# A change to a kernel

A Trainium2 kernel in raw Bass. Each change is traced through the code before it is run; then its result is given, and at the end why.

## The inputs

From the reference program:

~~~python
kernel_name = 'mk_metaformer_d1_conv_nhwc512_r4_e845f2'
~~~

The reference program's inputs, by name, type and shape:

~~~text
x: float32 [4, 32, 32, 128]
L0_conv_qkv_w: float32 [384, 128]
L0_conv_qkv_b: float32 [384]
L0_conv_proj_w: float32 [128, 128]
L0_conv_proj_b: float32 [128]
L0_ffn_gate_w: float32 [8, 128]
L0_ffn_gate_b: float32 [8]
L0_ffn_sw1: float32 [2, 512, 128]
L0_ffn_sb1: float32 [2, 512]
L0_ffn_sw2: float32 [2, 128, 512]
L0_ffn_sb2: float32 [2, 128]
L0_ffn_rw1: float32 [8, 512, 128]
L0_ffn_rb1: float32 [8, 512]
L0_ffn_rw2: float32 [8, 128, 512]
L0_ffn_rb2: float32 [8, 128]
~~~

## The kernel

This version passes the check below. Parts that the changes do not touch are left out, as marked.

~~~python
from contextlib import ExitStack
import numpy as np
import concourse.bass as bass
from concourse import mybir
F32 = mybir.dt.float32
F32R = mybir.dt.float32r
BF16 = mybir.dt.bfloat16
U32 = mybir.dt.uint32
I32 = mybir.dt.int32
ALU = mybir.AluOpType
ACT = mybir.ActivationFunctionType
AX = mybir.AxisListType
P = 128
C = 128
TOKENS = 4096
TILE = 512
TILES = TOKENS // TILE
SUBS = TILE // P
WIN = 64
SEQS = TILE // WIN
HEADS, HD = 16, 8
SCALE = HD ** -0.5
HPR = 4
UNITS = 4
SHARED, ROUTED, TOPK = 2, 8, 2
# ... lines 26 to 28 left out
MIN_NORMAL = 1.1754944e-38
ROW = C + 2 * ROUTED
REGION = TOKENS
# ... lines 32 to 38 stand in the diff
CHUNKS = A_CHUNKS + SLOTS * FC
# ... lines 40 to 46 stand in the diff
    at, out = 0, {}
    for name, n in cols.items():
        out[name] = slice(at, at + n)
        at += n
    return out, at
CONST_AT, CONST_N = offsets(CONST_COLS)
BIAS_AT, BIAS_N = offsets(BIAS_COLS)
def on(t):
    return 0 <= t < TILES
# ... lines 56 to 69 left out
def misc_bank_order():
# ... lines 71 to 86 left out
    out += [("zT", TILES + j) for j in range(SLOTS)]
# ... lines 88 to 91 left out
def build(nc, d):
    M_RING, RING = 3, 6
    X_RING, X2_RING = 4, 4
# ... lines 95 to 101 stand in the diff
        def psum(name, shape):
            return ctx.enter_context(nc.psum_tensor(name, shape, F32))
        def sem(name):
            return ctx.enter_context(nc.semaphore(name))
        scores_ps = psum("scores_ps", [P, 1024])
        tr_ps = psum("tr_ps", [P, TILE])
        misc_ps = psum("misc_ps", [P, TILE])
# ... lines 109 to 111 left out
        const, biases = sb("const", [P, CONST_N]), sb("biases", [P, BIAS_N])
        wqkv = sb("wqkv", [P, QKV_BLOCKS * P])
        gate_w = sb("gate_w", [P, ROUTED])
        gate_b = sb("gate_b", [P, SUBS * ROUTED])
        proj_b = sb("proj_b", [P, C])
        half_neg = sb("half_neg", [P, SUBS])
# ... lines 118 to 124 stand in the diff
        raw = [sb(f"raw{i}", [P, TILE]) for i in range(2)]
        stage = [sb(f"stage{i}", [P, 2, TILE], F32R) for i in range(2)]
        x_in = [sb(f"x_in{i}", [P, TILE]) for i in range(X_RING)]
# ... lines 128 to 136 left out
        xs, zrow = ([k_masked[i][:].rearrange("p s h m -> p (s h m)")[:, TILE * n:TILE * (n + 1)].rearrange(
            "p (s c) -> p s c", s=SUBS) for i in range(2)] for n in range(2))
        v_spread = [sb(f"v_spread{i}", [P, SEQS * (HEADS // 2) * 32 + 32]) for i in range(2)]
        smax = sb("smax", [P, UNITS, 16])
        probs = [sb(f"probs{i}", [P, 1024]) for i in range(UNITS)]
        probsT = [sb(f"probsT{i}", [P, 4, P]) for i in range(2)]
# ... lines 143 to 148 stand in the diff
        pairdiff = sb("pairdiff", [P, SUBS, ROUTED, ROUTED])
        beats = sb("beats", [P, SUBS, ROUTED, ROUTED])
# ... lines 151 to 157 stand in the diff
        ones8 = sb("ones8", [P, ROUTED])
        ntiles, ends = sb("ntiles", [P, ROUTED]), sb("ends", [P, ROUTED])
        past, past_ends = sb("past", [P, SLOTS, ROUTED]), sb("past_ends", [P, SLOTS, ROUTED])
        slot_e, slot_begin, slot_rel = (sb(n, [P, SLOTS]) for n in ("slot_e", "slot_begin", "slot_rel"))
        table = sb("table", [P, 2, SLOTS], I32)
# ... lines 163 to 169 left out
        base = [sb(f"base{i}", [P, TILE]) for i in range(2)]
        meta = [sb(f"meta{i}", [P, SUBS, 2]) for i in range(META_RING)]
        constants_in, pool_fills = sem("constants_in"), sem("pool_fills")
        tri_ready, b2_ready = sem("tri_ready"), sem("b2_ready")
        vb_ready, proj_b_ready = sem("vb_ready"), sem("proj_b_ready")
# ... lines 175 to 182 stand in the diff
        s1_written, xnT_ready, v_ready = sem("s1_written"), sem("xnT_ready"), sem("v_ready")
        misc_written, attn_ready, x2_ready = sem("misc_written"), sem("attn_ready"), sem("x2_ready")
        logits_ready, posb_ready, above_ready = sem("logits_ready"), sem("posb_ready"), sem("above_ready")
        rotated, q_ready, k_ready, k_masked_ready = sem("rotated"), sem("q_ready"), sem("k_ready"), sem("k_masked_ready")
        scores_half, scores_done = sem("scores_half"), sem("scores_done")
        max_done, shifted_ready, probs_ready = sem("max_done"), sem("shifted_ready"), sem("probs_ready")
        transposed, probsT_ready, rinvT_ready = sem("transposed"), sem("probsT_ready"), sem("rinvT_ready")
        stats2_done, mv2_done, rstd2_step = sem("stats2_done"), sem("mv2_done"), sem("rstd2_step")
# ... lines 191 to 197 stand in the diff
        up_done, gelu_done, hi_ready, lo_ready = sem("up_done"), sem("gelu_done"), sem("hi_ready"), sem("lo_ready")
        down_done, z_evicted, base_ready = sem("down_done"), sem("z_evicted"), sem("base_ready")
        base_stored = [sem(f"base_stored{i}") for i in range(2)]
        w_loaded = [sem(f"w_loaded{i}") for i in range(W_RING)]
# ... lines 202 to 208 stand in the diff
        ones_spread = const[:, CONST_AT["onesspread"]]
        ebase = const[:, CONST_AT["ebase"]]
# ... lines 211 to 216 stand in the diff
            if value > 0:
                eng.wait_ge(sem, value)
        def weights(g, down, low):
# ... lines 220 to 242 left out
        def misc_released(name, t):
            if name == "zT":
                return (base_ready, t + 1) if t < TILES else (zrow_ready, t - TILES + 1)
            if name[0] == "V":
                return attn_ready, t * UNITS + int(name[1]) + 1
# ... lines 248 to 251 left out
        def _(sp):
            sp.dma_start(x_in[0][:], d["x"][0]).then_inc(x_loaded[0], 16)
            sp.dma_start(const[:], d["const"]).then_inc(constants_in, 16)
            sp.dma_start(wqkv[:], d["wqkv"]).then_inc(constants_in, 16)
            sp.dma_start(biases[:], d["bias"]).then_inc(constants_in, 16)
# ... lines 257 to 263 stand in the diff
            def load_raw(n):
                wait(sp, w_lo_ready, n - 1)
                sp.dma_start(raw[n % 2][:], d["w12"][n]).then_inc(raw_loaded[n % 2], 16)
            def store_weights(n):
                sp.wait_ge(w_lo_ready, n + 1)
# ... lines 269 to 287 stand in the diff
                    load_raw(n + 1)
                if h == 1 and k + 3 < TILES and k >= 0:
                    wait(sp, x2_ready, k)
# ... lines 291 to 309 stand in the diff
                if j == 0:
                    sp.wait_ge(scattered[0], 16 * 2 * SUBS * TOPK * TILES // 4)
                    sp.wait_ge(scattered[1], 16 * 2 * SUBS * TOPK * TILES // 4)
                wait(sp, xs_transposed, j - 1)
                mine = d["tokens"][bass.ds(row, TILE), :].rearrange("(p s) c -> p s c", s=SUBS)
                sp.dma_start(xs[j % 2], mine[:, :, 0:C]).then_inc(xs_loaded[j % 2], 16)
# ... lines 316 to 318 left out
                sp.dma_start(w_now[j % W_RING][:].bitcast(F32),
                             d["w_parts"][bass.ds(e, 1), :, :].rearrange("o p n -> p (o n)").bitcast(F32))\
                    .then_inc(w_loaded[j % W_RING], 16)
                sp.dma_start(bias_now[j % W_RING][:],
# ... lines 323 to 336 stand in the diff
                before = S1_USE[name, t] - 1
                if before >= 0:
                    pe.wait_ge(*s1_released(*S1_ORDER[before]))
# ... lines 340 to 343 left out
            def scores(t, u, half):
# ... lines 345 to 347 left out
                if half == 0:
                    wait(pe, shifted_ready, t * UNITS + u)
                else:
                    pe.wait_ge(scores_half, t * UNITS + u + 1)
# ... lines 352 to 359 left out
            def probs_transposes(t, u, pair):
                n = 2 * (t * UNITS + u) + pair
                pe.wait_ge(probs_ready, t * UNITS + u + 1)
                wait(pe, probsT_ready, n)
                for b in range(4):
                    c0 = pair * 512 + b * P
                    mm = nc.tensor.transpose(tr_ps[:, b * P:(b + 1) * P], probs[u][:, c0:c0 + P], ident)
                mm.then_inc(transposed, 1)
            def values(t, u):
                misc_bank(f"V{u}", t)
                pe.wait_ge(v_ready, 2 * t + u // 2 + 1)
                pe.wait_ge(probsT_ready, 2 * (t * UNITS + u) + 2)
                for s in range(2):
                    for h2 in range(2):
                        for rg in range(HEADS // HPR):
                            c0 = 16 + ((2 * u + s) * (HEADS // 2) + 2 * rg + h2) * 32 - 16 * h2
                            nc.tensor.matmul(misc_ps[32 * rg:32 * rg + 32, s * WIN:(s + 1) * WIN],
                                             v_spread[t % 2][:, c0:c0 + 32],
                                             probsT[rg % 2][:, 2 * (rg // 2) + h2, s * WIN:(s + 1) * WIN],
                                             start=(h2 == 0), stop=(h2 == 1), skip_group_check=True)
                    for h2 in range(2):
                        for rg in range(HEADS // HPR):
                            mm = nc.tensor.matmul(misc_ps[32 * rg:32 * rg + 32, P + s * WIN:P + (s + 1) * WIN],
# ... lines 383 to 386 left out
            def x_transposes(t):
                s1_bank("xT", t)
                pe.wait_ge(xn_ready, t + 1)
                for s in range(SUBS):
                    mm = nc.tensor.transpose(s1_ps[:, s * P:(s + 1) * P], xn[:, s * P:(s + 1) * P], ident)
# ... lines 392 to 404 left out
            def out_projection(t):
                misc_bank("proj", t)
                for s in range(SUBS):
                    mm = nc.tensor.matmul(misc_ps[:, s * P:(s + 1) * P], attnT[:, s * P:(s + 1) * P],
# ... lines 409 to 438 left out
            def count():
                misc_bank("count", 0)
                pe.wait_ge(count_ready, TILES)
# ... lines 442 to 447 left out
            def up(g):
                i = x_of(g)
                if g < A_CHUNKS:
                    if g == 0:
                        pe.wait_ge(w_lo_ready, 2 * SHARED)
                    wait(pe, gelu_done, g - 1)
# ... lines 454 to 456 left out
                else:
                    wait(pe, gelu_done, g - 1 if g < A_CHUNKS + 4 else g - 3)
# ... lines 459 to 463 left out
            def down(g):
                group = x_of(g)
                first = g == 0 or x_of(g - 1) != group
                if first:
# ... lines 468 to 471 left out
                    else:
                        wait(pe, z_evicted, group)
# ... lines 474 to 482 left out
            def slot_transposes(j):
                if j == 0:
                    pe.wait_ge(probsT_ready, 2 * UNITS * TILES)
# ... lines 486 to 491 left out
            pe.wait_ge(constants_in, 16 * SETUP_DMAS)
            pe.wait_ge(vb_ready, 1)
            nc.tensor.matmul(misc_ps[:, 0:C], vb_wide[:], wqkv[:, 5 * P:6 * P], start=True, stop=True).then_inc(misc_written, 1)
            pe.wait_ge(pool_fills, POOL_FILLS)
# ... lines 496 to 583 left out
        def _(act):
# ... lines 585 to 587 left out
            def exp(t, u):
                act.wait_ge(shifted_ready, t * UNITS + u + 1)
                nc.scalar.activation(probs[u][:], probs[u][:], ACT.Exp, scale=SCALE).then_inc(probs_ready, 1)
            def copy_probsT(t, u, pair):
                n = 2 * (t * UNITS + u) + pair
                act.wait_ge(transposed, n + 1)
                if n >= 2:
                    v = n // 2 - 1
                    act.wait_ge(misc_written, MISC_USE[f"V{v % UNITS}", v // UNITS] + 1)
                nc.scalar.copy(probsT[pair][:].rearrange("p b n -> p (b n)"), tr_ps[:]).then_inc(probsT_ready, 1)
            def mask_k(t, h):
                if h == 0:
                    act.wait_ge(k_ready, t + 1)
                    wait(act, scores_done, (t - 1) * UNITS)
# ... lines 602 to 605 left out
            def spread_v(t, quad):
# ... lines 607 to 609 left out
                for h2 in range(2):
                    part = slice(64 * h2, 64 * h2 + 64)
                    groups = 4 * HEADS // 2
                    dst = v_spread[t % 2][part, 16 + quad * groups * 32:16 + (quad + 1) * groups * 32].rearrange(
                        "p (g w) -> p g w", w=32)[:, :, h2 * HD:(h2 + 1) * HD]
                    src = s1_ps[part, :].rearrange("p (g w) -> p g w", w=16)[:, :, h2 * HD:(h2 + 1) * HD]
# ... lines 616 to 620 left out
            def gelu(g):
                act.wait_ge(up_done, g + 1)
                wait(act, lo_ready, g - M_RING + 1)
                if g < A_CHUNKS:
                    b1 = bias("b1")[:, g % SH:g % SH + 1]
                    nc.scalar.activation(m[g % M_RING][:], up_bank(g), ACT.Gelu, bias=b1)
                    wait(act, down_done, g - RING + 1)
# ... lines 628 to 649 left out
            act.wait_ge(constants_in, 16 * SETUP_DMAS)
            act.wait_ge(pool_fills, POOL_FILLS)
            nc.scalar.copy(vb_wide[:], bias("v").broadcast_to([P, P])).then_inc(vb_ready, 1)
# ... lines 653 to 696 left out
            for g in range(A_CHUNKS, CHUNKS):
                j, n = divmod(g - A_CHUNKS, FC)
                gelu(g)
                if n == 1 and j + 1 < SLOTS:
# ... lines 701 to 703 left out
            evict_z(TILES + SLOTS - 1)
        @block.vector
        def _(dve):
            def row_stats(src, into, done):
                for s in range(SUBS):
                    op = nc.vector.bn_stats(into[:, s, :], src[:, s * P:(s + 1) * P])
                op.then_inc(done, 1)
            def merge_stats(t, stats_done, parts, mv, done):
                dve.wait_ge(stats_done, t + 1)
                nc.vector.tensor_copy(stats_seen[:], parts[:, 0, 0:1])
                for s in range(SUBS):
                    op = nc.vector.bn_aggr(mv[:, s, :], parts[:, s, :])
                op.then_inc(done, 1)
            def first_stats(t):
                dve.wait_ge(x_loaded[t % X_RING], 16 * (t // X_RING + 1))
                wait(dve, rstd1_step, 2 * t)
                row_stats(x_in[t % X_RING], stats, stats1_done)
                merge_stats(t, stats1_done, stats, mv1, mv1_done)
            def first_norm(t):
# ... lines 723 to 725 left out
                for s in range(SUBS):
                    op = nc.vector.tensor_scalar(xn[:, s * P:(s + 1) * P], x_in[t % X_RING][:, s * P:(s + 1) * P],
                                                 mv1[:, s, 0:1], rstd1[:, s:s + 1], ALU.subtract, ALU.mult)
                op.then_inc(xn_ready, 1)
            def second_norm(t):
                dve.wait_ge(rstd2_step, 2 * t + 2)
                if t >= 2:
                    dve.wait_ge(scattered[t % 2], 16 * 2 * SUBS * ((t - 2) // 2 + 1))
                for s in range(SUBS):
                    op = nc.vector.tensor_scalar(rows[t % 2][:, s, 0:C], x2[t % X2_RING][:, s * P:(s + 1) * P],
                                                 mv2[:, s, 0:1], rstd2[:, s:s + 1], ALU.subtract, ALU.mult)
                op.then_inc(xn2_ready, 1)
            def rotate(t, which, name, out, table):
                dve.wait_ge(s1_written, S1_USE[name, t] + 1)
                if which == 2:
                    wait(dve, k_masked_ready, t)
                if which == 1:
                    wait(dve, k_ready, t)
                if which == 3:
                    dve.wait_ge(q_ready, t + 1)
                nc.vector.scalar_tensor_tensor(
                    out=out[:].rearrange("p (s m) -> p s m", m=WIN),
                    in0=s1_ps[:].rearrange("p (s m) -> p s m", m=WIN),
                    scalar=bias(name), in1=table.unsqueeze(1).broadcast_to([P, SEQS, WIN]),
                    op0=ALU.add, op1=ALU.mult).then_inc(rotated, 1)
            def shift(t, u):
                n = t * UNITS + u
# ... lines 753 to 756 left out
                if t >= 1:
                    dve.wait_ge(transposed, 2 * (n - UNITS) + 2)
                nc.vector.tensor_tensor(probs[u][:].rearrange("p (g m) -> p g m", m=WIN), grid,
                                        smax[:, u, :].unsqueeze(2).broadcast_to([P, 16, WIN]),
                                        ALU.subtract).then_inc(shifted_ready, 1)
            def normalise(t, u):
# ... lines 763 to 769 stand in the diff
                nc.vector.tensor_tensor(x2[t % X2_RING][:], misc_ps[:], x_in[t % X_RING][:], ALU.add).then_inc(x2_ready, 1)
                dve.wait_ge(x2_ready, t + 1)
                wait(dve, rstd2_step, 2 * t)
                row_stats(x2[t % X2_RING], stats2, stats2_done)
                merge_stats(t, stats2_done, stats2, mv2, mv2_done)
            def gate_first(t):
                s0 = GATE_STEPS * t
                dve.wait_ge(misc_written, MISC_USE["gate", t] + 1)
                nc.vector.tensor_tensor(logits[:].rearrange("p s e -> p (s e)"), misc_ps[:, 0:SUBS * ROUTED],
                                        gate_b[:], ALU.add).then_inc(logits_ready, 1)
                dve.wait_ge(logits_ready, t + 1)
                nc.vector.tensor_reduce(lmax[:], logits[:], AX.X, ALU.max).then_inc(gate_step, 1)
                e_of_j = logits[:].unsqueeze(2).broadcast_to([P, SUBS, ROUTED, ROUTED])
                e_own = logits[:].unsqueeze(3).broadcast_to([P, SUBS, ROUTED, ROUTED])
                nc.vector.tensor_tensor(pairdiff[:], e_of_j, e_own, ALU.subtract).then_inc(gate_step, 1)
                dve.wait_ge(gate_step, s0 + 2)
                nc.vector.tensor_tensor(lshift[:], logits[:], lmax[:].unsqueeze(2).broadcast_to(G),
                                        ALU.subtract).then_inc(gate_step, 1)
                nc.vector.tensor_tensor(beats[:].rearrange("p s e j -> p (s e j)"),
                                        pairdiff[:].rearrange("p s e j -> p (s e j)"), tiebreak,
                                        ALU.is_ge).then_inc(gate_step, 1)
                dve.wait_ge(gate_step, s0 + 4)
                nc.vector.tensor_reduce(rank[t % 2][:], beats[:], AX.X, ALU.add).then_inc(gate_step, 1)
# ... lines 793 to 795 left out
                nc.vector.tensor_scalar(mask[t % 2][:, 0:SUBS, :], rank[t % 2][:], TOPK - 0.5, None,
# ... lines 797 to 800 left out
                with nc.allow_low_precision(reason="counts of at most 32 are exact"):
                    nc.vector.tensor_reduce(mask[(t + 1) % 2][:, SUBS, :], mask[t % 2][:].rearrange("p s e -> p e s"),
                                            AX.X, ALU.add).then_inc(count_ready, 1)
            def gate_second(t):
                s0 = GATE_STEPS * t
                dve.wait_ge(lexp_ready, t + 1)
                nc.vector.tensor_reduce(lsum[:], lexp[:], AX.X, ALU.add).then_inc(gate_step, 1)
                dve.wait_ge(gate_step, s0 + 6)
                nc.vector.reciprocal(linv[:], lsum[:]).then_inc(gate_step, 1)
# ... lines 810 to 816 stand in the diff
                flat = [P, SUBS * ROUTED]
                dve.wait_ge(misc_written, MISC_USE["pos", t] + 1)
                nc.vector.tensor_tensor(posb[:].rearrange("p s e -> p (s e)"), misc_ps[:, 0:SUBS * ROUTED], ebase,
                                        ALU.add).then_inc(posb_ready, 1)
                dve.wait_ge(posb_ready, t + 1)
                for i in range(TOPK):
# ... lines 823 to 832 stand in the diff
                nc.vector.tensor_tensor(above[:], misc_ps[:, 0:ROUTED].unsqueeze(2).broadcast_to([P, ROUTED, ROUTED]),
                                        thresholds, ALU.is_gt).then_inc(above_ready, 1)
                dve.wait_ge(above_ready, 1)
                nc.vector.tensor_reduce(ntiles[:], above[:], AX.X, ALU.add).then_inc(table_step, 1)
                dve.wait_ge(table_step, 1)
                nc.vector.tensor_tensor_scan(ends[:], ones8[:], ntiles[:], 0.0, ALU.mult, ALU.add).then_inc(table_step, 1)
                dve.wait_ge(table_step, 2)
                wide = ends[:].unsqueeze(1).broadcast_to([P, SLOTS, ROUTED])
                nc.vector.tensor_tensor(past[:], slot_no, wide, ALU.is_ge).then_inc(table_step, 1)
                dve.wait_ge(table_step, 3)
                nc.vector.tensor_reduce(slot_e[:], past[:], AX.X, ALU.add).then_inc(table_step, 1)
                nc.vector.tensor_tensor(past_ends[:], past[:], wide, ALU.mult).then_inc(table_step, 1)
# ... lines 845 to 848 left out
                nc.vector.scalar_tensor_tensor(out=slot_rel[:], in0=slot_begin[:], scalar=-float(TILE), in1=slot_row,
                                               op0=ALU.mult, op1=ALU.add).then_inc(table_step, 1)
                dve.wait_ge(table_step, 8)
                nc.vector.scalar_tensor_tensor(out=table[:, 1, :], in0=slot_e[:], scalar=float(REGION), in1=slot_rel[:],
                                               op0=ALU.mult, op1=ALU.add).then_inc(table_ready, 1)
# ... lines 854 to 857 left out
            def low_part(g):
                if g < A_CHUNKS:
                    dve.wait_ge(gelu_done, g + 1)
                    wait(dve, down_done, g - RING + 1)
# ... lines 862 to 865 left out
            def add_base(t):
                dve.wait_ge(misc_written, MISC_USE["zT", t] + 1)
                if t >= 2:
                    dve.wait_ge(base_stored[t % 2], 16 * (t // 2))
                nc.vector.tensor_tensor(base[t % 2][:], misc_ps[:], x2[t % X2_RING][:], ALU.add).then_inc(base_ready, 1)
# ... lines 871 to 874 left out
                nc.vector.tensor_tensor(x_lo[i][:], tr_ps[:], x_hi[i][:].bitcast(F32), ALU.subtract).then_inc(xs_lo_ready, 1)
            def weigh(j):
# ... lines 877 to 883 stand in the diff
            first_stats(0)
            first_norm(0)
            dve.wait_ge(constants_in, 16 * SETUP_DMAS)
            nc.vector.tensor_tensor(b2_shared[:], bias("b2")[:, 0:1], bias("b2")[:, 1:2], ALU.add).then_inc(b2_ready, 1)
            nc.vector.tensor_copy(tri_bf[:], const[:, CONST_AT["tri"]]).then_inc(tri_ready, 1)
            dve.wait_ge(misc_written, 1)
            nc.vector.tensor_tensor(proj_b[:], misc_ps[:, 0:C], proj_b[:], ALU.add).then_inc(proj_b_ready, 1)
            dve.wait_ge(pool_fills, POOL_FILLS)
            for k, h in halves():
# ... lines 893 to 898 left out
                if h == 0 and on(k - 2):
                    places(k - 2)
# ... lines 901 to 906 stand in the diff
                    rotate(k + 1, 3, "ks", sines, sin)
                if h == 1 and on(k - 1):
                    second_norm(k - 1)
                if on(k):
                    shift(k, b)
                if on(t):
# ... lines 913 to 920 stand in the diff
                    first_stats(k + 2)
                if shared:
# ... lines 923 to 925 left out
                if h == 0 and on(k + 1):
                    rotate(k + 1, 1, "qs", sines, sin)
                if h == 0 and on(k - 1):
                    residual(k - 1)
                if h == 0 and on(k + 1):
                    rotate(k + 1, 2, "k", k_rot, cos)
# ... lines 932 to 941 left out
            for g in range(A_CHUNKS, CHUNKS):
                j, n = divmod(g - A_CHUNKS, FC)
# ... lines 944 to 946 left out
                    weigh(j - 2)
                if n == 1 and j + 1 < SLOTS:
# ... lines 949 to 954 stand in the diff
                pool.wait_ge(done, t + 1)
                nc.gpsimd.tensor_tensor(ve[:], mv[:, :, 1], eps[:], ALU.add).then_inc(step, 1)
                pool.wait_ge(step, 2 * t + 1)
                nc.gpsimd.tensor_tensor(rstd[:], ve[:], half_neg[:], ALU.pow).then_inc(step, 1)
            def bias_x(t):
                pool.wait_ge(xn_ready, t + 1)
                pool.wait_ge(proj_b_ready, 1)
                grid = x_in[t % X_RING][:].rearrange("p (s c) -> p s c", s=SUBS)
                nc.gpsimd.tensor_tensor(grid, grid, proj_b[:].unsqueeze(1).broadcast_to([P, SUBS, C]),
                                        ALU.add).then_inc(xres_ready, 1)
            def add_sines(t, which, out, ready):
                pool.wait_ge(rotated, 4 * t + 2 * which + 2)
                nc.gpsimd.tensor_tensor(out[:], out[:], sines[:], ALU.add).then_inc(ready, 1)
            def x_low(t):
                pool.wait_ge(x_hi_ready, t + 1)
# ... lines 970 to 989 stand in the diff
                e, down = divmod(n, 2)
                if e < SHARED:
# ... lines 992 to 995 left out
                    both = stage[n % 2][:]
                nc.gpsimd.tensor_copy(both[:, 0, :], raw[n % 2][:]).then_inc(w_hi_ready, 1)
# ... lines 998 to 1015 stand in the diff
            nc.gpsimd.memset(ones_bf[:], 1.0).then_inc(pool_fills, 1)
            nc.gpsimd.memset(ones8[:], 1.0).then_inc(pool_fills, 1)
# ... lines 1018 to 1021 left out
            nc.gpsimd.memset(v_spread[0][:], 0.0).then_inc(pool_fills, 1)
            nc.gpsimd.memset(v_spread[1][:], 0.0).then_inc(pool_fills, 1)
            pool.wait_ge(constants_in, 16 * SETUP_DMAS)
            bias_x(0)
            for k, h in halves():
                n = 2 * (k + 1) + h
# ... lines 1028 to 1033 stand in the diff
                        scatter(k - 2)
# ... lines 1035 to 1052 stand in the diff
    rows, cols = np.divmod(np.arange(WIN), 8)
    cos, sin = np.zeros((P, WIN), np.float32), np.zeros((P, WIN), np.float32)
    for ch in range(P):
        c = ch % HD
        pos = (rows if c < HD // 2 else cols).astype(np.float32)
        angle = pos * inv[(c % (HD // 2)) // 2]
        cos[ch] = np.cos(angle)
        sin[ch] = np.sin(angle) * (-1.0 if c % 2 == 0 else 1.0)
    headmask = (np.arange(P)[:, None] % 32 // HD == np.arange(HPR)[None]).astype(np.float32)
    e, j = np.meshgrid(np.arange(ROUTED), np.arange(ROUTED), indexing="ij")
    tiebreak = np.where(j < e, 0.0, MIN_NORMAL).astype(np.float32).reshape(-1)
    tiebreak = np.broadcast_to(np.tile(tiebreak, SUBS), (P, SUBS * ROUTED * ROUTED))
    tri = np.triu(np.ones((P, P), np.float32), 1)
    spread = np.zeros((P, 48), np.float32)
    spread[:64, 16:24] = 1.0
    spread[64:, 24:32] = 1.0
    def wide(a):
        return np.broadcast_to(np.asarray(a, np.float32).reshape(-1), (P, np.size(a)))
    ebase = wide(np.tile(np.arange(ROUTED) * REGION, SUBS))
# ... lines 1072 to 1082 stand in the diff
def images(y):
    y = y.reshape(4, 2, 2, 2, 2, 8, 8, C)
    return y.transpose(0, 1, 5, 3, 2, 6, 4, 7).reshape(4, 32, 32, C)
def kernel(x, L0_conv_qkv_w, L0_conv_qkv_b, L0_conv_proj_w, L0_conv_proj_b, L0_ffn_gate_w, L0_ffn_gate_b,
# ... lines 1087 to 1089 left out
    A = np.asarray
    swap = np.arange(P).reshape(-1, 2)[:, ::-1].reshape(-1)
# ... lines 1092 to 1094 left out
    const, pattern = constants()
    w1 = np.concatenate([A(L0_ffn_sw1), A(L0_ffn_rw1)])
    w2 = np.concatenate([A(L0_ffn_sw2), A(L0_ffn_rw2)])
    up = w1.transpose(0, 2, 1)
    down = w2.reshape(SHARED + ROUTED, C, FC, P).transpose(0, 3, 2, 1).reshape(SHARED + ROUTED, P, TILE)
    w12 = np.stack([up, down], axis=1).reshape(W_BLOCKS, P, TILE)
    b1 = A(L0_ffn_sb1).reshape(SH, P).T
    bias_r = np.zeros((ROUTED, P, EXPERT_BIAS), np.float32)
    bias_r[:, :, 0:FC] = A(L0_ffn_rb1).reshape(ROUTED, FC, P).transpose(0, 2, 1)
    bias_r[:, :, FC] = A(L0_ffn_rb2)
    arrays = {
        "x": windows(A(x)).reshape(TILES, SUBS, P, C).transpose(0, 2, 1, 3).reshape(TILES, P, TILE),
        "wqkv": np.concatenate([q_w.T, q_w[swap].T, k_w.T, k_w[swap].T, v_w.T, A(L0_conv_proj_w).T], axis=1),
        "bias": np.concatenate([q_b[:, None], q_b[swap][:, None], k_b[:, None], k_b[swap][:, None], v_b[:, None], b1,
                                A(L0_ffn_sb2).T], axis=1),
        "const": const, "pattern": pattern,
        "proj_b": np.tile(A(L0_conv_proj_b), (P, 1)),
        "gate_w": A(L0_ffn_gate_w).T,
        "gate_b": np.tile(A(L0_ffn_gate_b), (P, SUBS)),
# ... lines 1114 to 1117 left out
    d, ins = {}, {}
    for name, a in arrays.items():
        ins[f"{name}_dram"] = a = np.ascontiguousarray(a)
# ... lines 1121 to 1127 stand in the diff
~~~

## The check

Each version is built for the chip and then run in the instruction-level simulator with its race detector on. The run must end, and the outputs must be finite and agree with the reference within bounds. A version can fail by a data race, a semaphore race, a deadlock, NaN or inf, wrong values, a read of memory that it has not written, or a refusal by the build. The simulator fills memory that was never written with NaN and refuses most reads of bytes that still belong to an earlier tile. The race detector takes semaphore waits and drains, with what follows from them, as order. Queue order serves between TensorE's matmuls and transposes, except in the row-tile case below; on another engine it does not order a compute instruction's write after an earlier compute instruction's read, whatever the distance. It also counts as data races, when nothing orders them, two engines on one PSUM bank and 32-partition quadrant, reads included; two matmuls from different row tiles of one tiling mode into one bank and quadrant; and two Pool instructions in which different Q7 cores both read or both write the same 16 partitions, the cores being counted from each operand's start partition. A wait on an engine's compute instruction covers its earlier compute instructions. Most reads of SBUF or PSUM bytes last written under another tensor's name are refused, padding included.

## Change 1, to the kernel above

~~~diff
--- before.py
+++ after.py
@@ -32,7 +32,8 @@
 SLOTS = (TOPK * TOKENS + ROUTED * (TILE - 1)) // TILE
 SPARE = SLOTS - TOPK * TOKENS // TILE
 ROWS = ROUTED * REGION + SPARE * TILE
-OUT_ROWS = TOKENS + TILE
+PART_ROWS = TOPK * TOKENS + (ROUTED + SPARE) * TILE
+FILL_PIECES = ROUTED * TILES + SPARE
 W_BLOCKS = 2 * (SHARED + ROUTED)
 EXPERT_COLS = 4 * TILE
 A_CHUNKS = TILES * SH
@@ -40,7 +41,7 @@
 QKV_BLOCKS = 6
 CONST_COLS = {"ident": P, "cos": WIN, "sin": WIN, "headmask": HPR, "tiebreak": SUBS * ROUTED * ROUTED,
               "tri": P, "onesspread": 48, "ebase": SUBS * ROUTED, "thresholds": ROUTED * ROUTED,
-              "slot": SLOTS * ROUTED, "slotrow": SLOTS}
+              "slot": SLOTS * ROUTED, "slotrow": SLOTS, "rowno": TILES * SUBS}
 BIAS_COLS = {"q": 1, "qs": 1, "k": 1, "ks": 1, "v": 1, "b1": SH, "b2": SHARED}
 EXPERT_BIAS = 8
 def offsets(cols):
@@ -95,7 +96,7 @@
     W_RING, META_RING = 3, 4
     C_LAG = 3
     GATE_STEPS = 8
-    SETUP_DMAS, POOL_FILLS = 7, 9
+    SETUP_DMAS, POOL_FILLS = 6, 9
     with ExitStack() as ctx:
         def sb(name, shape, dt=F32):
             return ctx.enter_context(nc.sbuf_tensor(name, shape, dt))
@@ -118,7 +119,6 @@
         eps_conv, eps_ffn = sb("eps_conv", [P, SUBS]), sb("eps_ffn", [P, SUBS])
         tri_bf, ones_bf = sb("tri_bf", [P, P], BF16), sb("ones_bf", [P, P], BF16)
         vb_wide, b2_shared = sb("vb_wide", [P, P]), sb("b2_shared", [P, 1])
-        pattern = sb("pattern", [P, SUBS, ROW])
         w_shared = [sb(f"w_shared{e}", [P, EXPERT_COLS], F32R) for e in range(SHARED)]
         w_now = [sb(f"w_now{i}", [P, EXPERT_COLS], F32R) for i in range(W_RING)]
         bias_now = [sb(f"bias_now{i}", [P, EXPERT_BIAS]) for i in range(W_RING)]
@@ -143,6 +143,9 @@
         rinvT = sb("rinvT", [P, P])
         attnT = sb("attnT", [P, TILE])
         x2 = [sb(f"x2_{i}", [P, TILE]) for i in range(X2_RING)]
+        base_end = [probs[i // 2][:, i % 2 * TILE:(i % 2 + 1) * TILE] for i in range(TILES)]
+        part_end = [[v_spread[i // 4][:, i % 4 * TILE:(i % 4 + 1) * TILE] for i in range(TILES)],
+                    [(x_in if i < 4 else x2)[i % 4][:] for i in range(TILES)]]
         G = [P, SUBS, ROUTED]
         logits, lshift, lexp = sb("logits", G), sb("lshift", G), sb("lexp", G)
         lmax, lsum, linv = (sb(n, [P, SUBS]) for n in ("lmax", "lsum", "linv"))
@@ -151,7 +154,7 @@
         rank = [sb(f"rank{i}", G) for i in range(2)]
         chosen, posb = sb("chosen", G), sb("posb", G)
         picked = sb("picked", [P, TOPK, SUBS, ROUTED])
-        idx = sb("idx", [P, TOPK, SUBS], U32)
+        idx = [sb(f"idx{i}", [P, TOPK, SUBS], U32) for i in range(2)]
         mask = [sb(f"mask{i}", [P, SUBS + 1, ROUTED], BF16) for i in range(2)]
         rows = [sb(f"rows{i}", [P, SUBS, ROW]) for i in range(2)]
         above = sb("above", [P, ROUTED, ROUTED])
@@ -175,8 +178,7 @@
         raw_loaded = [sem(f"raw_loaded{i}") for i in range(2)]
         w_hi_ready, w_lo_ready = sem("w_hi_ready"), sem("w_lo_ready")
         w_stored = [sem(f"w_stored{i}") for i in range(2)]
-        filled = [sem(f"filled{i}") for i in range(TILES + 1)]
-        pad_zeroed = sem("pad_zeroed")
+        filled = sem("filled")
         x_loaded = [sem(f"x_loaded{i}") for i in range(X_RING)]
         stats1_done, mv1_done, rstd1_step = sem("stats1_done"), sem("mv1_done"), sem("rstd1_step")
         xn_ready, xres_ready = sem("xn_ready"), sem("xres_ready")
@@ -191,7 +193,7 @@
         xn2_ready, xn2T_ready = sem("xn2_ready"), sem("xn2T_ready")
         x_hi_ready, x_lo_ready, xs_lo_ready = sem("x_hi_ready"), sem("x_lo_ready"), sem("xs_lo_ready")
         gate_step, lexp_ready, mask_ready = sem("gate_step"), sem("lexp_ready"), sem("mask_ready")
-        count_ready, cw_ready, tok_ready, idx_ready = sem("count_ready"), sem("cw_ready"), sem("tok_ready"), sem("idx_ready")
+        count_ready, cw_ready, rowno_ready, idx_ready = sem("count_ready"), sem("cw_ready"), sem("rowno_ready"), sem("idx_ready")
         picked_ready = sem("picked_ready")
         scattered = [sem(f"scattered{i}") for i in range(2)]
         table_step, table_ready = sem("table_step"), sem("table_ready")
@@ -202,7 +204,9 @@
         xs_loaded = [sem(f"xs_loaded{i}") for i in range(2)]
         meta_loaded = [sem(f"meta_loaded{i}") for i in range(META_RING)]
         xs_transposed, zrow_ready = sem("xs_transposed"), sem("zrow_ready")
-        added = [sem(f"added{i}") for i in range(2)]
+        sent = [sem(f"sent{i}") for i in range(2)]
+        base_loaded, parts_loaded = sem("base_loaded"), [sem(f"parts_loaded{i}") for i in range(TILES)]
+        first_added, both_added, out_stored = sem("first_added"), sem("both_added"), sem("out_stored")
         ident = const[:, CONST_AT["ident"]]
         cos, sin = const[:, CONST_AT["cos"]], const[:, CONST_AT["sin"]]
         headmask, tiebreak = const[:, CONST_AT["headmask"]], const[:, CONST_AT["tiebreak"]]
@@ -211,6 +215,7 @@
         thresholds = const[:, CONST_AT["thresholds"]].rearrange("p (e i) -> p e i", e=ROUTED)
         slot_no = const[:, CONST_AT["slot"]].rearrange("p (j e) -> p j e", e=ROUTED)
         slot_row = const[:, CONST_AT["slotrow"]]
+        row_no = const[:, CONST_AT["rowno"]].rearrange("p (t s) -> p t s", s=SUBS)
         def bias(name):
             return biases[:, BIAS_AT[name]]
         def wait(eng, sem, value):
@@ -257,7 +262,6 @@
             sp.dma_start(gate_w[:], d["gate_w"]).then_inc(constants_in, 16)
             sp.dma_start(gate_b[:], d["gate_b"]).then_inc(constants_in, 16)
             sp.dma_start(proj_b[:], d["proj_b"]).then_inc(constants_in, 16)
-            sp.dma_start(pattern[:].rearrange("p s c -> p (s c)"), d["pattern"]).then_inc(constants_in, 16)
             sp.dma_start(x_in[1][:], d["x"][1]).then_inc(x_loaded[1], 16)
             sp.dma_start(raw[0][:], d["w12"][0]).then_inc(raw_loaded[0], 16)
             sp.dma_start(x_in[2][:], d["x"][2]).then_inc(x_loaded[2], 16)
@@ -269,19 +273,16 @@
                 e, down = divmod(n - 2 * SHARED, 2)
                 dst = d["w_parts"][e].rearrange("p (l b f) -> p l b f", l=2, b=2)[:, :, down, :]
                 sp.dma_start(dst.bitcast(F32), stage[n % 2][:].bitcast(F32)).then_inc(w_stored[n % 2], 16)
-            def fill(b):
-                src = pattern[:].rearrange("p s c -> p (s c)")
-                if b < TILES:
-                    dst = d["tokens"][0:ROUTED * REGION, :].rearrange("(e b p s) c -> b p e (s c)", e=ROUTED, p=P, s=SUBS)[b]
-                    n = ROUTED
-                else:
-                    dst = d["tokens"][ROUTED * REGION:ROWS, :].rearrange("(e p s) c -> p e (s c)", p=P, s=SUBS)
-                    n = SPARE
-                sp.dma_start(dst, src.unsqueeze(1).broadcast_to([P, n, SUBS * ROW])).then_inc(filled[b], 16)
+            def fill(first, last):
+                for i in range(first, min(last, FILL_PIECES)):
+                    b, e = divmod(i, ROUTED)
+                    row = e * REGION + b * TILE if b < TILES else ROUTED * REGION + e * TILE
+                    sp.dma_start(d["tokens"][row:row + TILE, :].rearrange("(p s) c -> p (s c)", s=SUBS),
+                                 d["pattern"][e if b < TILES else ROUTED + e]).then_inc(filled, 16)
             def store_base(t):
                 sp.wait_ge(base_ready, t + 1)
-                dst = d["out"][t * TILE:(t + 1) * TILE, :].rearrange("(s p) c -> p s c", p=P)
-                sp.dma_start(dst, base[t % 2][:].rearrange("p (s c) -> p s c", s=SUBS)).then_inc(base_stored[t % 2], 16)
+                dst = d["base"][t * TILE:(t + 1) * TILE, :].rearrange("(p s) c -> p (s c)", s=SUBS)
+                sp.dma_start(dst, base[t % 2][:]).then_inc(base_stored[t % 2], 16)
             for k, h in halves():
                 n = 2 * (k + 1) + h
                 if n + 1 < W_BLOCKS:
@@ -291,19 +292,19 @@
                     sp.dma_start(x_in[(k + 3) % X_RING][:], d["x"][k + 3]).then_inc(x_loaded[(k + 3) % X_RING], 16)
                 if 2 * SHARED <= n < W_BLOCKS:
                     store_weights(n)
-                if h == 1 and k + 1 <= TILES:
-                    if k == -1:
-                        sp.wait_ge(constants_in, 16 * SETUP_DMAS)
-                        sp.dma_start(d["out"][TOKENS:OUT_ROWS, :].rearrange("(p s) c -> p s c", s=SUBS),
-                                     pattern[:, :, 0:C]).then_inc(pad_zeroed, 16)
-                    fill(k + 1)
+                if k == -1 and h == 1:
+                    fill(0, ROUTED)
+                if k >= 0 and 2 * k + h < 2 * TILES:
+                    at = ROUTED + (2 * k + h) * ROUTED // 2
+                    for i in range(ROUTED // 4):
+                        wait(sp, transposed, (2 * k + h) * UNITS + 2 * i - 2)
+                        fill(at + 2 * i, at + 2 * i + 2)
                 if h == 1 and on(k - 3):
                     store_base(k - 3)
             sp.wait_ge(table_ready, 1)
             wait(sp, w_stored[0], 16 * ROUTED)
             wait(sp, w_stored[1], 16 * ROUTED)
-            for b in range(TILES + 1):
-                sp.wait_ge(filled[b], 16)
+            sp.wait_ge(filled, 16 * FILL_PIECES)
             for j in range(SLOTS):
                 e = sp.value_load(table[0:1, 0, j:j + 1], min_val=0, max_val=ROUTED - 1)
                 row = sp.value_load(table[0:1, 1, j:j + 1], min_val=0, max_val=ROWS - TILE)
@@ -323,14 +324,30 @@
                              d["bias_r"][bass.ds(e, 1), :, :].rearrange("o p n -> p (o n)"))\
                     .then_inc(w_loaded[j % W_RING], 16)
                 if j >= META_RING:
-                    sp.wait_ge(added[j % 2], 16 * SUBS * ((j - META_RING) // 2 + 1))
+                    sp.wait_ge(sent[j % 2], 16 * SUBS * ((j - META_RING) // 2 + 1))
                 sp.dma_start(meta[j % META_RING][:], mine[:, :, bass.ds(e * 2 + C, 2)])\
                     .then_inc(meta_loaded[j % META_RING], 16)
                 if j == 1:
                     store_base(TILES - 1)
+                if j == 2:
+                    for i in range(2):
+                        sp.wait_ge(base_stored[i], 16 * TILES // 2)
+                if 3 <= j < 3 + TILES:
+                    t = j - 3
+                    sp.dma_start(base_end[t], d["base"][t * TILE:(t + 1) * TILE, :].rearrange("(p s) c -> p (s c)", s=SUBS))\
+                        .then_inc(base_loaded, 16)
             for i in range(2):
-                sp.wait_ge(base_stored[i], 16 * TILES // 2)
-                sp.wait_ge(added[i], 16 * SUBS * ((SLOTS + 1 - i) // 2))
+                sp.wait_ge(sent[i], 16 * SUBS * ((SLOTS + 1 - i) // 2))
+            for t in range(TILES):
+                for i in range(TOPK):
+                    first = i * TOKENS + t * TILE
+                    sp.dma_start(part_end[i][t], d["parts"][first:first + TILE, :].rearrange("(p s) c -> p (s c)", s=SUBS))\
+                        .then_inc(parts_loaded[t], 16)
+            for t in range(TILES):
+                sp.wait_ge(both_added, t + 1)
+                sp.dma_start(d["out"][t * TILE:(t + 1) * TILE, :].rearrange("(p s) c -> p (s c)", s=SUBS), base_end[t])\
+                    .then_inc(out_stored, 16)
+            sp.wait_ge(out_stored, 16 * TILES)
         @block.tensor
         def _(pe):
             def s1_bank(name, t):
@@ -763,7 +780,8 @@
                 dve.wait_ge(misc_written, MISC_USE[f"V{u}", t] + 1)
                 nc.vector.reciprocal(rinvT[:], misc_ps[:, P:2 * P]).then_inc(rinvT_ready, 1)
                 dve.wait_ge(rinvT_ready, t * UNITS + u + 1)
-                nc.vector.tensor_tensor(attnT[:, u * P:(u + 1) * P], misc_ps[:, 0:P], rinvT[:], ALU.mult).then_inc(attn_ready, 1)
+                nc.vector.tensor_tensor(attnT[:, u * P:(u + 1) * P], misc_ps[:, 0:P], rinvT[:],
+                                        ALU.mult).then_inc(attn_ready, 1)
             def residual(t):
                 dve.wait_ge(misc_written, MISC_USE["proj", t] + 1)
                 dve.wait_ge(xres_ready, t + 1)
@@ -810,7 +828,11 @@
                 nc.vector.scalar_tensor_tensor(out=chosen[:], in0=rank[t % 2][:], scalar=TOPK - 0.5, in1=lexp[:],
                                                op0=ALU.is_lt, op1=ALU.mult).then_inc(gate_step, 1)
                 dve.wait_ge(gate_step, s0 + 8)
-                into = rows[t % 2][:, :, C:ROW].rearrange("p s (e two) -> p s e two", two=2)[:, :, :, 0]
+                pairs = rows[t % 2][:, :, C:ROW].rearrange("p s (e two) -> p s e two", two=2)
+                into = pairs[:, :, :, 0]
+                nc.vector.scalar_tensor_tensor(out=pairs[:, :, :, 1].bitcast(I32), in0=rank[t % 2][:], scalar=float(TOKENS),
+                                               in1=row_no[:, t, :].unsqueeze(2).broadcast_to(G),
+                                               op0=ALU.mult, op1=ALU.add).then_inc(rowno_ready, 1)
                 nc.vector.tensor_tensor(into, chosen[:], linv[:].unsqueeze(2).broadcast_to(G), ALU.mult).then_inc(cw_ready, 1)
             def places(t):
                 s0 = GATE_STEPS * t
@@ -823,10 +845,10 @@
                     nc.vector.scalar_tensor_tensor(out=picked[:, i], in0=rank[t % 2][:], scalar=float(i), in1=posb[:],
                                                    op0=ALU.is_equal, op1=ALU.mult).then_inc(picked_ready, 1)
                 dve.wait_ge(picked_ready, TOPK * (t + 1))
-                if t >= 1:
-                    dve.wait_ge(scattered[(t - 1) % 2], 16 * 2 * SUBS * ((t - 1) // 2 + 1))
+                if t >= 2:
+                    dve.wait_ge(scattered[t % 2], 16 * 2 * SUBS * ((t - 2) // 2 + 1))
                 with nc.allow_low_precision(reason="row numbers are whole and exact"):
-                    nc.vector.tensor_reduce(idx[:].rearrange("p i s -> p (i s)"),
+                    nc.vector.tensor_reduce(idx[t % 2][:].rearrange("p i s -> p (i s)"),
                                             picked[:].rearrange("p i s e -> p (i s) e"), AX.X, ALU.add).then_inc(idx_ready, 1)
             def slot_table():
                 dve.wait_ge(misc_written, MISC_USE["count", 0] + 1)
@@ -877,7 +899,7 @@
                 dve.wait_ge(misc_written, MISC_USE["zT", TILES + j] + 1)
                 dve.wait_ge(meta_loaded[j % META_RING], 16 * (j // META_RING + 1))
                 if j >= 2:
-                    dve.wait_ge(added[j % 2], 16 * SUBS * (j // 2))
+                    dve.wait_ge(sent[j % 2], 16 * SUBS * (j // 2))
                 nc.vector.tensor_tensor(zrow[j % 2], misc_ps[:].rearrange("p (s c) -> p s c", s=SUBS),
                                         meta[j % META_RING][:, :, 0:1].broadcast_to([P, SUBS, C]),
                                         ALU.mult).then_inc(zrow_ready, 1)
@@ -901,6 +923,8 @@
                     if k - 2 == TILES - 1:
                         gate_second(k - 2)
                         slot_table()
+                if h == 1 and on(k - 2) and k - 2 < TILES - 1:
+                    gate_second(k - 2)
                 if shared:
                     low_part(g0)
                 if h == 1 and on(k + 1):
@@ -913,8 +937,6 @@
                     normalise(t, ua)
                 if shared:
                     low_part(g0 + 1)
-                if h == 1 and on(k - 2) and k - 2 < TILES - 1:
-                    gate_second(k - 2)
                 if h == 0 and on(k + 1):
                     rotate(k + 1, 0, "q", q_rot[(k + 1) % 2], cos)
                 if h == 1 and on(k + 2):
@@ -949,6 +971,12 @@
                     slot_low(j + 1)
             weigh(SLOTS - 2)
             weigh(SLOTS - 1)
+            dve.wait_ge(base_loaded, 16 * TILES)
+            for t in range(TILES):
+                dve.wait_ge(parts_loaded[t], 32)
+                nc.vector.tensor_tensor(base_end[t], base_end[t], part_end[0][t], ALU.add).then_inc(first_added, 1)
+                dve.wait_ge(first_added, t + 1)
+                nc.vector.tensor_tensor(base_end[t], base_end[t], part_end[1][t], ALU.add).then_inc(both_added, 1)
         @block.gpsimd
         def _(pool):
             def inverse_std(t, mv, ve, rstd, eps, done, step):
@@ -970,20 +998,15 @@
                 if t >= 2:
                     pool.wait_ge(up_done, (t - 1) * SH)
                 nc.gpsimd.tensor_tensor(x_lo[t % 2][:], xn2T[:], x_hi[t % 2][:].bitcast(F32), ALU.subtract).then_inc(x_lo_ready, 1)
-            def token_numbers(t):
-                if t >= 2:
-                    pool.wait_ge(scattered[t % 2], 16 * 2 * SUBS * ((t - 2) // 2 + 1))
-                into = rows[t % 2][:, :, C:ROW].rearrange("p s (e two) -> p s e two", two=2)[:, :, :, 1].bitcast(I32)
-                nc.gpsimd.iota(into, pattern=[[P, SUBS], [0, ROUTED]], base=t * TILE, channel_multiplier=1).then_inc(tok_ready, 1)
             def scatter(t):
-                pool.wait_ge(filled[t], 16)
-                pool.wait_ge(tok_ready, t + 1)
+                pool.wait_ge(filled, 16 * (t + 1) * ROUTED)
+                pool.wait_ge(rowno_ready, t + 1)
                 pool.wait_ge(cw_ready, t + 1)
                 pool.wait_ge(idx_ready, t + 1)
                 for i in range(TOPK):
                     for s in range(SUBS):
                         nc.gpsimd.indirect_dma_start(
-                            out=d["tokens"], out_offset=bass.IndirectOffsetOnAxis(ap=idx[:, i, s:s + 1], axis=0),
+                            out=d["tokens"], out_offset=bass.IndirectOffsetOnAxis(ap=idx[t % 2][:, i, s:s + 1], axis=0),
                             in_=rows[t % 2][:, s, :], in_offset=None).then_inc(scattered[t % 2], 16)
             def split_weights(n):
                 pool.wait_ge(raw_loaded[n % 2], 16 * (n // 2 + 1))
@@ -998,18 +1021,12 @@
                 pool.wait_ge(w_hi_ready, n + 1)
                 nc.gpsimd.tensor_tensor(both[:, 1, :], raw[n % 2][:], both[:, 0, :].bitcast(F32),
                                         ALU.subtract).then_inc(w_lo_ready, 1)
-            def add_rows(j):
-                if j == 0:
-                    pool.wait_ge(base_stored[0], 16 * TILES // 2)
-                    pool.wait_ge(base_stored[1], 16 * TILES // 2)
-                    pool.wait_ge(pad_zeroed, 16)
-                else:
-                    pool.wait_ge(added[(j - 1) % 2], 16 * SUBS * ((j - 1) // 2 + 1))
+            def send_rows(j):
                 pool.wait_ge(zrow_ready, j + 1)
                 for s in range(SUBS):
                     nc.gpsimd.indirect_dma_start(
-                        out=d["out"], out_offset=bass.IndirectOffsetOnAxis(ap=meta[j % META_RING][:, s, 1:2].bitcast(U32), axis=0),
-                        in_=zrow[j % 2][:, s, :], in_offset=None, compute_op=ALU.add).then_inc(added[j % 2], 16)
+                        out=d["parts"], out_offset=bass.IndirectOffsetOnAxis(ap=meta[j % META_RING][:, s, 1:2].bitcast(U32), axis=0),
+                        in_=zrow[j % 2][:, s, :], in_offset=None).then_inc(sent[j % 2], 16)
             nc.gpsimd.memset(half_neg[:], -0.5).then_inc(pool_fills, 1)
             nc.gpsimd.memset(eps_conv[:], EPS_CONV).then_inc(pool_fills, 1)
             nc.gpsimd.memset(eps_ffn[:], EPS_FFN).then_inc(pool_fills, 1)
@@ -1028,6 +1045,8 @@
                 if n < W_BLOCKS:
                     split_weights(n)
                 if h == 0:
+                    if on(k - 3) and k - 3 < TILES - 2:
+                        scatter(k - 3)
                     if on(k + 1):
                         add_sines(k + 1, 0, q_rot[(k + 1) % 2], q_ready)
                     if k - 2 == TILES - 1:
@@ -1035,18 +1054,17 @@
                     if on(k - 1):
                         inverse_std(k - 1, mv2, ve2, rstd2, eps_ffn, mv2_done, rstd2_step)
                 else:
+                    if k - 2 == TILES - 2:
+                        scatter(k - 2)
                     if on(k + 1):
                         add_sines(k + 1, 1, k_rot, k_ready)
                     if on(k + 2):
                         inverse_std(k + 2, mv1, ve1, rstd1, eps_conv, mv1_done, rstd1_step)
                         bias_x(k + 2)
-                    if on(k - 2) and k - 2 < TILES - 1:
-                        scatter(k - 2)
                     if on(k - 1):
                         x_low(k - 1)
-                        token_numbers(k - 1)
             for j in range(SLOTS):
-                add_rows(j)
+                send_rows(j)
 def constants():
     ident = np.eye(P, dtype=np.float32)
     inv = (1.0 / np.float32(10000.0) ** (np.arange(0, HD // 2, 2, dtype=np.float32) / np.float32(HD // 2))).astype(np.float32)
@@ -1072,11 +1090,12 @@
     thresholds = wide(np.tile(np.arange(ROUTED) * TILE, ROUTED))
     slot = wide(np.repeat(np.arange(SLOTS), ROUTED))
     slotrow = wide(np.arange(SLOTS) * TILE)
-    const = np.concatenate([ident, cos, sin, headmask, tiebreak, tri, spread, ebase, thresholds, slot, slotrow], axis=1)
-    pattern = np.zeros((P, SUBS, ROW), np.float32)
-    numbers = (TOKENS + np.arange(SUBS)[None] * P + np.arange(P)[:, None]).astype(np.int32).view(np.float32)
-    pattern[:, :, C + 1::2] = numbers[:, :, None]
-    return np.ascontiguousarray(const), pattern.reshape(P, SUBS * ROW)
+    rowno = np.arange(TILES * TILE, dtype=np.float32).reshape(TILES, P, SUBS).transpose(1, 0, 2).reshape(P, TILES * SUBS)
+    const = np.concatenate([ident, cos, sin, headmask, tiebreak, tri, spread, ebase, thresholds, slot, slotrow, rowno], axis=1)
+    pattern = np.zeros((ROUTED + SPARE, P, SUBS, ROW), np.float32)
+    numbers = TOPK * TOKENS + np.arange((ROUTED + SPARE) * TILE).reshape(ROUTED + SPARE, P, SUBS)
+    pattern[..., C + 1::2] = numbers.astype(np.int32).view(np.float32)[..., None]
+    return np.ascontiguousarray(const), pattern.reshape(ROUTED + SPARE, P, SUBS * ROW)
 def windows(x):
     x = x.reshape(4, 2, 8, 2, 2, 8, 2, C)
     return x.transpose(0, 1, 4, 3, 6, 2, 5, 7).reshape(TOKENS, C)
@@ -1121,7 +1140,10 @@
         d[name] = nc.dram_tensor(f"{name}_dram", a.shape, mybir.dt.from_np(a.dtype), kind="ExternalInput").ap()
     d["w_parts"] = nc.dram_tensor("w_parts_dram", (ROUTED, P, EXPERT_COLS), F32R, kind="Internal").ap()
     d["tokens"] = nc.dram_tensor("tokens_dram", (ROWS, ROW), F32, kind="Internal").ap()
-    d["out"] = nc.dram_tensor("out_0_dram", (OUT_ROWS, C), F32, kind="ExternalOutput").ap()
+    d["base"] = nc.dram_tensor("base_dram", (TOKENS, C), F32, kind="Internal").ap()
+    d["parts"] = nc.dram_tensor("parts_dram", (PART_ROWS, C), F32, kind="Internal").ap()
+    d["out"] = nc.dram_tensor("out_0_dram", (TOKENS, C), F32, kind="ExternalOutput").ap()
     build(nc, d)
     r = _run(nc, [ins], core_ids=[0])
-    return images(r.results[0]["out_0_dram"][:TOKENS])
+    y = r.results[0]["out_0_dram"].reshape(TILES, P, SUBS, C).transpose(0, 2, 1, 3)
+    return images(y.reshape(TOKENS, C))
~~~

### Trace

1. The diff, in order.
   - Constants: `PART_ROWS`, `FILL_PIECES` and a `rowno` column are new. `SETUP_DMAS` goes from 7 to 6 and `pattern` leaves SBUF.
   - Buffers: `base_end` and `part_end` alias `probs`, `v_spread`, `x_in` and `x2`. `idx` becomes two buffers.
   - Semaphores: the list `filled[b]` becomes one `filled`. `pad_zeroed`, `tok_ready` and `added` go. `rowno_ready`, `sent`, `base_loaded`, `parts_loaded`, `first_added`, `both_added` and `out_stored` arrive.
   - SP: fills are cut into pieces paced by `transposed`. The base goes to `d["base"]` and is reloaded, and a final load and store tail is added.
   - DVE: row numbers are computed in `gate_second`, which moves earlier. `places` uses `idx[t % 2]`, `weigh` waits on `sent`, and final adds are new.
   - Pool: `token_numbers` goes, `scatter` moves and waits on cumulative `filled`, and `send_rows` replaces `add_rows`.
   - Host: new `rowno`, patterns, DRAM tensors and output layout.

2. Counts. SLOTS = (8192 + 8·511)//512 = 12280//512 = 23, and SPARE = 7. FILL_PIECES = 64 + 7 = 71. The setup DMAs on `constants_in` are const, wqkv, bias, gate_w, gate_b and proj_b: 6, as the constant says. Fill pieces: `fill(0, 8)` at k=-1; at k=0, h=0, `at` = 8, pieces 8..11; at k=3, h=1, `at` = 36, pieces 36..39; at k=7, h=1, `at` = 68, pieces 68..71, clipped to 70. All 71 are issued once. Piece 64 has b = 8, e = 0, row 32768 and pattern 8. Piece 70 uses pattern 14, the last of 15.

3. Do the aliases fit? `probs[i]` has 1024 columns, so four hold eight base tiles. `v_spread` has 8·8·32 + 32 = 2080 columns, and four tiles take 2048. `x_in` and `x2` are rings of four, one tile each. These sizes fit.

4. Are the aliased buffers free? Base loads start at j=3. By then SP has passed `wait(sp, xs_transposed, j - 1)`, and PE's `slot_transposes(0)` waited `probsT_ready` for 64, which follows every read of `probs`. The part loads come after all `sent`, hence after every `weigh`. `x2[7 % 4]` was last read by `add_base`, whose `base_ready` SP awaited in `store_base(TILES - 1)`. `v_spread` was read by `values`, before the projections that feed those base tiles. `k_masked`, under `xs` and `zrow`, is not reused. These close.

5. Are `d["parts"]` rows all written? A chosen expert has rank 0 or 1, and its pair carries `rank·4096 + row_no`, covering 0..8191 exactly. `row_no` is t·512 + p·4 + s, matching the `(p s)` store. But token s·128 + p of a tile is the one at partition p, sub s; `base` and `parts` therefore hold that token at row p·4 + s. The host's `reshape(TILES, P, SUBS, C).transpose(0, 2, 1, 3)` restores it. Padding rows begin at 8192. Expert e leaves at most one partly used tile, so its 512 padding numbers do not repeat. Maximum 8192 + 15·512 = 15872 = PART_ROWS. Values close.

6. `rows` and `idx` reuse. `gate_second(t)` writes `rows[t % 2]` after `second_norm(t)` waited `scattered[t % 2]` for tile t-2. `places(t)` waits the same count before writing `idx[t % 2]`. With t=2: 16·2·4·1 = 128, the eight scatters of tile 0. Tile 2's scatter needs `idx_ready` 3, so it cannot contribute. The count is exact.

7. Could the moved scatters deadlock? `second_norm(t)` runs at k = t+1, h=1 and needs scatter(t-2), which Pool issues at k = t+1, h=0. Scatters 0..5 come at h=0, 6 at k=8, h=1, and 7 at k=9, h=0, each once. Its inputs come from DVE at k = t+2, before. SP's pacing asks, for k=3, h=1, i=1, `transposed` 28: halfway through tile 3. The final request is 60 of 64. No cycle appears in the printed lines.

8. `sent`. `weigh(j)` waits `sent[j % 2]` for 64·(j//2), all earlier sends of that parity, before `zrow_ready` releases send j. At j=4 SP waits 64; send 2 is held until `weigh(2)` has itself seen 64. Exact. Accumulation into `out` has gone, and rows are distinct, so consecutive sends need no mutual order.

9. `base_loaded` is awaited only at 128, `parts_loaded[t]` at 32, `out_stored` at 128: each the full total. `base_stored` retains its parity pair.

10. `filled`. Each piece ends with `.then_inc(filled, 16)`, and `scatter(t)` has `pool.wait_ge(filled, 16 * (t + 1) * ROUTED)`. Does 128 imply that pieces 0..7 landed? SP never waits on `filled` until the end. `fill(8, 10)` at k=0 asks for `transposed` -2, which `wait` skips, and the next asks for 0, also skipped. Pieces 8..11 are thus issued with pieces 0..7 possibly in flight. The Trainium skill, on DMA, states that a DMA adds 1 per finished engine, that completion is not FIFO per issuing engine, and that two in-flight DMAs sharing a semaphore can meet a wait before the earlier has landed.

11. Does `transposed` pacing close it? For scatter(0), pieces 8..35 need no Pool wait on `filled` before them. A middle case: scatter(3) wants 512, pieces 0..31, and runs at k=6. Tile 4's pieces 32..39 are issued at SP k=3 after `transposed` 22..28, which depends on attention of tiles 2 and 3. Those need Pool's `add_sines` at k=1 and 2, before even scatter(0). By this pacing alone, pieces 32..39 are therefore unordered after the completion of 0..31, and can supply part of the 512. Every value but the final 16·71 has this defect.

12. Consequence: a fill of `tokens` can land after the scatter into the same rows. The old form waited each `filled[b]` at 16, its only increment. The semaphore condition exists on every schedule by program structure; the memory overlap is its follow-on.

13. Weighing: aliases, row numbers, `idx`, `sent` and the loop order close. The fault left is the shared `filled` with partial waits while more DMAs are in flight. The forecast is a semaphore race at `scatter`'s wait, with a data race on `tokens` as the second reading.

Verdict before the run: it fails with a semaphore race (chance of passing: 14 in 100).

### Result

The version passed the check. It also gave the right result on a Trainium2 chip.

## Why change 1 passed

A near version failed with a data race:

~~~text
RaceCondition: Single-core race (core 0)
WRITE(parts_dram) without proper synchronization with prior op WRITE(parts_dram) that updates sent0 to 16, but this WRITE only waited on sent0 >= 0. Both are SDMA packets (numbered per (queue, engine) ring, over the whole run, in the order their producers registered them): prior is packet #64 on SWDGE queue 0 (qPoolDynamic) engine 0; current is packet #68 on SWDGE queue 0 (qPoolDynamic) engine 0: same ring (engine 0), but no packet from #64 up to (not including) #68 carries DMB or WB, and a bit on the later packet itself orders nothing before it. Remedy: DMB or WB on the earlier packet (or one [cut]
[cut]
~~~

From that version to this one (the hunks that bear on the fault; 4 others are left out):

~~~diff
--- before.py
+++ after.py
@@ -33,5 +33,5 @@
 SPARE = SLOTS - TOPK * TOKENS // TILE
 ROWS = ROUTED * REGION + SPARE * TILE
-PART_ROWS = TOPK * TOKENS + TILE
+PART_ROWS = TOPK * TOKENS + (ROUTED + SPARE) * TILE
 FILL_PIECES = ROUTED * TILES + SPARE
 W_BLOCKS = 2 * (SHARED + ROUTED)
@@ -281,5 +279,5 @@
                     row = e * REGION + b * TILE if b < TILES else ROUTED * REGION + e * TILE
                     sp.dma_start(d["tokens"][row:row + TILE, :].rearrange("(p s) c -> p (s c)", s=SUBS),
-                                 pattern[:].rearrange("p s c -> p (s c)")).then_inc(filled, 16)
+                                 d["pattern"][e if b < TILES else ROUTED + e]).then_inc(filled, 16)
             def store_base(t):
                 sp.wait_ge(base_ready, t + 1)
@@ -1096,8 +1093,8 @@
     rowno = np.arange(TILES * TILE, dtype=np.float32).reshape(TILES, P, SUBS).transpose(1, 0, 2).reshape(P, TILES * SUBS)
     const = np.concatenate([ident, cos, sin, headmask, tiebreak, tri, spread, ebase, thresholds, slot, slotrow, rowno], axis=1)
-    pattern = np.zeros((P, SUBS, ROW), np.float32)
-    numbers = (TOPK * TOKENS + np.arange(SUBS)[None] * P + np.arange(P)[:, None]).astype(np.int32).view(np.float32)
-    pattern[:, :, C + 1::2] = numbers[:, :, None]
-    return np.ascontiguousarray(const), pattern.reshape(P, SUBS * ROW)
+    pattern = np.zeros((ROUTED + SPARE, P, SUBS, ROW), np.float32)
+    numbers = TOPK * TOKENS + np.arange((ROUTED + SPARE) * TILE).reshape(ROUTED + SPARE, P, SUBS)
+    pattern[..., C + 1::2] = numbers.astype(np.int32).view(np.float32)[..., None]
+    return np.ascontiguousarray(const), pattern.reshape(ROUTED + SPARE, P, SUBS * ROW)
 def windows(x):
     x = x.reshape(4, 2, 8, 2, 2, 8, 2, C)
~~~

The easiest place to break is `send_rows`. Tile j+1's scatter into `d["parts"]` is issued without waiting for tile j's, since `weigh(j)` waits only on `sent[j % 2]`. It is sound only if their destination rows never coincide. Real rows are `rank` times 4096 plus `row_no`, each used once. Padding rows are kept apart by `numbers = TOPK * TOKENS + np.arange((ROUTED + SPARE) * TILE)` and by the source `d["pattern"][e if b < TILES else ROUTED + e]`. An expert has at most one partly used tile, so each of its 512 numbers is used at most once.

The near version gave every piece the same 512 numbers. The token scatters are 8·2·4 = 64 Pool DMAs, so packets #64 and #68 are likely the first scatters of sends 0 and 1. The message says the later one waited only on `sent0 >= 0`. Which rows met is not printed.

The shared `filled` is also sound. Pool's `split_weights` waits for a full `raw_loaded` on a load that SP issued after the fills the next scatter needs. By the Trainium skill's page on DMA, each of the 16 engines' increments is strongly ordered and lands after all its earlier writes. Those fills and their increments have therefore landed already. That the detector credits this chain is inferred from the pass.

The trace in hindsight. Step 10 took "SP never waits on `filled` until the end" as proof that fills 0..7 may be in flight at Pool's wait, and step 11 looked only at `transposed` pacing. Neither followed other SP DMAs. `scatter(3)` at k=6, h=0 comes after `split_weights(14)`, whose `pool.wait_ge(raw_loaded[n % 2], 16 * (n // 2 + 1))` needs the load issued at SP k=5, h=1. Pieces 24..31 were issued at SP k=2. That load has 128 as its slowest dimension, hence 16 engines, and the fills use 16 too, so its full count puts pieces 0..31 behind it. The same holds up to `scatter(6)`, after `split_weights(19)`; `scatter(7)` follows it too, with every fill issued by k=7. The 512 is met before pieces 32..39 matter.

Pieces 32..35 may indeed be issued before 0..31 complete, as step 11 says, but at Pool's wait they cannot stand in for a missing piece. Step 11's "can supply part of the 512", read for that wait, and "Every value but the final" are thus false, as are step 12's late fill and "on every schedule", and step 13's ranking. The skill's warning on a shared semaphore was applied without its strong-order rule. Steps 5 and 8 correctly gave the distinct rows.

To carry over. When several DMAs share one semaphore with partial waits, check whether the waiting engine already awaited the full count of a later 16-engine DMA on the same queue before calling the count inexact. When scatters run without mutual waits, check that padding destinations are distinct as well.
